# A change to a kernel

A Trainium2 kernel in Tile for eight cores. Each change is traced through the code before it is run; then its result is given, and at the end why.

## The inputs

From the reference program:

~~~python
kernel_name = 'mk_flamingo_gated_d1_seqx_r8_c4bdaf'
~~~

The reference program's inputs, by name, type and shape, before any split over the cores:

~~~text
x: bfloat16 [64, 64, 128]
ctx_1024: bfloat16 [64, 64, 128]
g_xattn: bfloat16 [1]
g_ffn: bfloat16 [1]
L0_ffn_shared_w1: bfloat16 [512, 128]
L0_ffn_shared_w2: bfloat16 [128, 512]
L0_ffn_experts_w1: bfloat16 [8, 512, 128]
L0_ffn_experts_w2: bfloat16 [8, 128, 512]
L0_ffn_gate_w: bfloat16 [8, 128]
~~~

## The kernel

This version passes the check below.

~~~python
import concourse.bass as bass
import concourse.tile as tile
from concourse import mybir
from concourse.replica_groups import get_dma_mask_from_physical, logical_to_physical_core_id
from concourse.libnrt import PhysicalAddress
F32 = mybir.dt.float32
BF16 = mybir.dt.bfloat16
ALU = mybir.AluOpType
ACT = mybir.ActivationFunctionType
ENG = mybir.EngineType
P = 128
NT = 4
BATCH = 64
NE = 8
NX = NE + 1
OWN = NE // 2
MINE = (1, 3, 5, 6)
MATE = (2, 4, 7, 8)
COLUMN = {e: c for c, e in enumerate(MINE + MATE)}
HID = 512
NJ = HID // P
LAG = 3
EPS = 1e-5
def input_shard_spec():
    return {
        "x": (("core_a", "core_b", "hbm"), None, None),
        "ctx_1024": (("core_a", "core_b", "hbm"), None, None),
        "L0_ffn_experts_w1": ("hbm", None, None),
        "L0_ffn_experts_w2": ("hbm", None, None),
    }
def kernel(tc, ins, outs):
    nc = tc.nc
    with (
        tc.sbuf_pool(name="const", bufs=1) as const,
        tc.sbuf_pool(name="work", bufs=1) as work,
        tc.sbuf_pool(name="hp", bufs=4) as hp,
        tc.psum_pool(name="pup", bufs=4) as pup,
        tc.psum_pool(name="pdn", bufs=3) as pdn,
        tc.psum_pool(name="ptr", bufs=1) as ptr,
    ):
        wT = [const.tile([P, 2, NJ, P], BF16, name=f"wT{e}") for e in range(NX)]
        recv = [work.tile([P, 8, P], BF16, name=f"recv{t}") for t in range(NT)]
        res = [work.tile([P, P], BF16, name=f"res{t}") for t in range(NT)]
        with tc.collective(replica_groups=[list(range(8))],
                           shared_outs=[r[:] for r in recv] + [wT[e][:] for e in MATE],
                           sems=2 * NT + OWN) as cc:
            with tc.manual_schedule(engines={ENG.PE, ENG.Activation, ENG.DVE, ENG.Pool, ENG.SP}):
                body(tc, nc, cc, ins, outs[0], const, work, hp, pup, pdn, ptr, wT, recv, res)
def body(tc, nc, cc, ins, out, const, work, hp, pup, pdn, ptr, wT, recv, res):
    xa = work.tile([P, NT, P], BF16, name="xa")
    ka = work.tile([P, NT, P], BF16, name="ka")
    xt = [xa[:, t] for t in range(NT)]
    kt = [ka[:, t] for t in range(NT)]
    gx = const.tile([P, 1], BF16, name="gx")
    gf = const.tile([P, 1], BF16, name="gf")
    gwt = const.tile([NE, P], BF16, name="gwt")
    rows = {n: ins[n].rearrange("b s d -> (b s) d").rearrange("(t p) d -> p t d", p=P) for n in ("x", "ctx_1024")}
    ew1 = ins["L0_ffn_experts_w1"].rearrange("e (p j) d -> p e j d", j=NJ)
    ew2 = ins["L0_ffn_experts_w2"].rearrange("e d h -> d e h")
    w1, w2 = {}, {}
    def load(which, first, n):
        dst, shape, name = ((w1, [P, n, NJ, P], "w1"), (w2, [P, n, HID], "w2"))[which]
        t = const.tile(shape, BF16, name=f"{name}_{first}")
        if first is None:
            src = (ins["L0_ffn_shared_w1"].rearrange("(p j) d -> p j d", j=NJ), ins["L0_ffn_shared_w2"][:, :])[which]
            nc.sync.dma_start(out=t[:, 0], in_=src)
            dst[0] = t[:, 0]
        else:
            nc.sync.dma_start(out=t[:], in_=(ew1[:, first:first + n], ew2[:, first:first + n])[which])
            for i in range(n):
                dst[MINE[first + i]] = t[:, i]
    nc.sync.dma_start(out=xa[:, 0:1], in_=rows["x"][:, 0:1])
    nc.scalar.dma_start(out=ka[:, 0:1], in_=rows["ctx_1024"][:, 0:1])
    nc.scalar.dma_start(out=ka[:, 1:], in_=rows["ctx_1024"][:, 1:])
    load(0, 0, 1)
    load(0, None, 1)
    load(1, 0, 1)
    nc.sync.dma_start(out=xa[:, 1:], in_=rows["x"][:, 1:])
    load(1, None, 1)
    load(0, 1, 1)
    load(1, 1, 1)
    nc.sync.dma_start(out=gwt[:], in_=ins["L0_ffn_gate_w"][:, :])
    load(0, 2, 2)
    load(1, 2, 2)
    nc.scalar.dma_start(out=gf[:], in_=ins["g_ffn"][:].partition_broadcast(P))
    nc.scalar.preload_act_table(ACT.Silu)
    ident = const.tile([P, P], BF16, name="ident")
    zero = const.tile([P, P], BF16, name="zero")
    mask = const.tile([P, P], F32, name="mask")
    perm = const.tile([NE, NE], BF16, name="perm")
    perms = const.tile([NE, 2 * NE], BF16, name="perms")
    mhalf = const.tile([P, 1], F32, name="mhalf")
    tg = const.tile([P, 3], F32, name="tg")
    nc.vector.memset(ident[:], 0.0)
    nc.vector.memset(zero[:], 0.0)
    nc.gpsimd.affine_select(out=ident[:], in_=ident[:], compare_op=ALU.not_equal, fill=1.0,
                            base=0, pattern=[[-1, P]], channel_multiplier=1)
    nc.vector.memset(mhalf[:], -0.5)
    nc.vector.memset(mask[:], 0.0)
    for k in range(0, P, BATCH):
        nc.vector.memset(mask[k:k + BATCH, k:k + BATCH], 1.0)
    nc.gpsimd.affine_select(out=mask[:], in_=mask[:], compare_op=ALU.is_ge, fill=0.0,
                            base=0, pattern=[[1, P]], channel_multiplier=-1)
    nc.gpsimd.dma_start(out=gx[:], in_=ins["g_xattn"][:].partition_broadcast(P))
    st, sps, aps, gtmp = {}, {}, {}, {}
    per_tile = lambda name, shape, dt: [work.tile(shape, dt, name=f"{name}{t}") for t in range(NT)]
    kT = per_tile("kT", [P, P], BF16)
    q = per_tile("q", [P, P], BF16)
    pT = per_tile("pT", [P, P], BF16)
    x1 = per_tile("x1_", [P, P], F32)
    xn = per_tile("xn", [P, P], BF16)
    xT = per_tile("xT", [P, P], BF16)
    acc = per_tile("acc", [P, P], F32)
    gates = per_tile("gates", [P, NE], F32)
    def copy(eng, dst, src):
        (eng.copy if eng is nc.scalar else eng.tensor_copy)(dst, src)
    def stats(src, t, tag):
        s6 = work.tile([P, 6], F32, name=f"s6{tag}{t}")
        mv = work.tile([P, 2], F32, name=f"mv{tag}{t}")
        rs = work.tile([P, 1], F32, name=f"rs{tag}{t}")
        nc.vector.bn_stats(s6[:], src)
        nc.vector.bn_aggr(mv[:], s6[:])
        nc.vector.tensor_scalar(rs[:], mv[:, 1:2], EPS, None, ALU.add)
        nc.gpsimd.tensor_tensor(rs[:], rs[:], mhalf[:], ALU.pow)
        st[tag, t] = mv, rs
    def norm(dst, src, t, tag):
        mv, rs = st[tag, t]
        nc.vector.tensor_scalar(dst, src, mv[:, 0:1], rs[:], ALU.subtract, ALU.mult)
    def warm(n):
        wps = pdn.tile([P, P], F32, name="dps")
        for _ in range(n):
            nc.tensor.matmul(wps[:], lhsT=zero[:], rhs=zero[:], start=True, stop=True)
    def prep(e, which, eng):
        tps = pup.tile([P, NJ, P], BF16, name="ups")
        src = w1[e] if which == 0 else w2[e].rearrange("d (p j) -> d j p", j=NJ)
        for j in range(NJ):
            nc.tensor.transpose(tps[:, j], src[:, j], ident[:])
        copy(eng, wT[e][:, which], tps[:])
    def keys(t, eng):
        kps = ptr.tile([P, P], BF16, name="tps")
        nc.tensor.transpose(kps[:], kt[t], ident[:])
        copy(eng, kT[t][:], kps[:])
    def scores(t):
        sps[t] = pdn.tile([P, P], F32, name="dps")
        nc.tensor.matmul(sps[t][:], lhsT=kT[t][:], rhs=kT[t][:], start=True, stop=True)
    def masked(t):
        nc.vector.tensor_tensor(pT[t][:], sps[t][:], mask[:], ALU.mult)
    def attend(t):
        aps[t] = pdn.tile([P, P], F32, name="dps")
        nc.tensor.matmul(aps[t][:], lhsT=ident[:], rhs=q[t][:], start=True, stop=False)
        nc.tensor.matmul(aps[t][:], lhsT=pT[t][:], rhs=q[t][:], start=False, stop=True)
    def residual(t):
        nc.vector.scalar_tensor_tensor(x1[t][:], aps[t][:], tg[:, 0:1], xt[t], ALU.mult, ALU.add)
    def transposed(t, eng):
        xps = ptr.tile([P, P], BF16, name="tps")
        nc.tensor.transpose(xps[:], xn[t][:], ident[:])
        copy(eng, xT[t][:], xps[:])
    def gate_rows():
        gps = ptr.tile([P, NE], F32, name="tps")
        nc.tensor.matmul(gps[:], lhsT=gwt[:], rhs=perm[:], start=True, stop=True)
        gwT = const.tile([P, NE], BF16, name="gwT")
        nc.scalar.copy(gwT[:], gps[:])
        gtmp["w"] = gwT
    def top2(t):
        lps = ptr.tile([P, NE], F32, name="tps")
        nc.tensor.matmul(lps[:], lhsT=xT[t][:], rhs=gtmp["w"][:], start=True, stop=True)
        lg = work.tile([P, NE], F32, name=f"lg{t}")
        m8 = work.tile([P, 8], F32, name=f"m8{t}")
        df = work.tile([P, 1], F32, name=f"df{t}")
        th = work.tile([P, 1], F32, name=f"th{t}")
        nc.vector.tensor_copy(lg[:], lps[:])
        nc.vector.max(m8[:], lg[:])
        nc.vector.tensor_tensor(df[:], m8[:, 0:1], m8[:, 1:2], ALU.subtract)
        nc.scalar.activation(th[:], df[:], ACT.Tanh, scale=0.5)
        gtmp[t] = lg, m8, th
    def softmax2(t):
        lg, m8, th = gtmp[t]
        ga = work.tile([P, 1], F32, name=f"ga{t}")
        gb = work.tile([P, 1], F32, name=f"gb{t}")
        t1 = work.tile([P, NE], F32, name=f"t1{t}")
        t2 = work.tile([P, NE], F32, name=f"t2{t}")
        wide = lambda a: a.broadcast_to([P, NE])
        v = nc.vector
        v.tensor_tensor(t1[:], lg[:], wide(m8[:, 0:1]), ALU.is_ge)
        v.tensor_tensor(ga[:], th[:], tg[:, 1:2], ALU.mult)
        v.tensor_tensor(t2[:], lg[:], wide(m8[:, 1:2]), ALU.is_ge)
        v.scalar_tensor_tensor(gb[:], ga[:], -0.5, tg[:, 2:3], ALU.mult, ALU.add)
        v.tensor_tensor(t1[:], t1[:], wide(ga[:]), ALU.mult)
        v.tensor_tensor(t2[:], t2[:], wide(gb[:]), ALU.mult)
        v.tensor_tensor(gates[t][:], t1[:], t2[:], ALU.add)
    def share(i):
        for arm in tc.SwitchCoreId([ENG.Pool], n=128):
            rank = arm.logical % 8
            half = rank % 2
            here, there = (logical_to_physical_core_id(arm.logical - rank + r) for r in (rank, rank ^ 1))
            if i == 0:
                nc.gpsimd.tensor_copy(perm[:], perms[:, OWN * half:OWN * half + NE])
            to = PhysicalAddress.from_phys(there, node_id=arm.node_id_4)
            cc.remote_dma(wT[MATE[i]][:], wT[MINE[i]][:], remote_sem=cc.sems[i], pid=to.pnc, routing_id=to.rid,
                          dma_engine_mask=get_dma_mask_from_physical(here, there))
            count = bin(get_dma_mask_from_physical(there, here)).count("1")
            cc.wait_inc(cc.sems[i], count, acquire=[wT[MATE[i]][:]])
    V, A = nc.vector, nc.scalar
    warm(20)
    stats(xt[0], 0, "a")
    for k in range(2):
        nc.gpsimd.tensor_copy(perms[:, k * NE:(k + 1) * NE], ident[0:NE, 0:NE])
    keys(0, V)
    warm(4)
    nc.scalar.activation(tg[:, 0:1], gx[:], ACT.Tanh)
    scores(0)
    norm(q[0][:], xt[0], 0, "a")
    prep(1, 0, A)
    masked(0)
    attend(0)
    residual(0)
    prep(0, 0, A)
    prep(1, 1, A)
    stats(x1[0][:], 0, "b")
    keys(1, V)
    prep(0, 1, A)
    scores(1)
    prep(3, 0, A)
    share(0)
    norm(xn[0][:], x1[0][:], 0, "b")
    transposed(0, V)
    stats(xt[1], 1, "a")
    nc.scalar.activation(tg[:, 1:2], gf[:], ACT.Tanh)
    nc.vector.tensor_scalar(tg[:, 2:3], tg[:, 1:2], 0.5, None, ALU.mult)
    steps = [(t, e) for t in range(NT) for e in range(NX)]
    hid, dps = {}, {}
    def up(k):
        t, e = steps[k]
        ups = pup.tile([P, NJ, P], F32, name="ups")
        for j in range(NJ):
            nc.tensor.matmul(ups[:, j], lhsT=wT[e][:, 0, j], rhs=xT[t][:], start=True, stop=True)
        hid[k] = hp.tile([P, NJ, P], BF16, name="hid")
        nc.scalar.activation(hid[k][:], ups[:], ACT.Silu)
    def down(k):
        t, e = steps[k]
        d = pdn.tile([P, P], F32, name="dps")
        for j in range(NJ):
            nc.tensor.matmul(d[:], lhsT=hid[k][:, j], rhs=wT[e][:, 1, j], start=(j == 0), stop=(j == NJ - 1))
        gate = tg[:, 1:2] if e == 0 else gates[t][:, COLUMN[e]:COLUMN[e] + 1]
        nc.vector.scalar_tensor_tensor((res if e == NX - 1 else acc)[t][:], d[:], gate,
                                       (x1 if e == 0 else acc)[t][:], ALU.mult, ALU.add)
    hooks = {k: [] for k in range(len(steps) + LAG)}
    for t in range(1, NT):
        z = NX * (t - 1)
        if t > 1:
            hooks[z] += [lambda t=t: keys(t, A), lambda t=t: stats(xt[t], t, "a")]
            hooks[z + 1] += [lambda t=t: scores(t)]
        hooks[z + 2] += [lambda t=t: norm(q[t][:], xt[t], t, "a"), lambda t=t: masked(t)]
        hooks[z + 3] += [lambda t=t: attend(t)]
        hooks[z + 4] += [lambda t=t: residual(t)]
        hooks[z + 5] += [lambda t=t: stats(x1[t][:], t, "b")]
        hooks[z + 7] += [lambda t=t: norm(xn[t][:], x1[t][:], t, "b")]
        hooks[z + 8] += [lambda t=t: transposed(t, A)]
    for t in range(NT):
        z = NX * t
        hooks[z + 1] += [lambda t=t: top2(t)]
        hooks[z + 3] += [lambda t=t: softmax2(t)]
    hooks[0] += [lambda: prep(3, 1, A), lambda: share(1)]
    hooks[1] = [gate_rows] + hooks[1] + [lambda: prep(MINE[2], 0, A)]
    hooks[2] += [lambda: prep(MINE[3], 0, A)]
    hooks[3] += [lambda: prep(MINE[2], 1, V), lambda: share(2)]
    hooks[4] += [lambda: prep(MINE[3], 1, A), lambda: share(3)]
    for k in range(len(steps) + LAG):
        for f in hooks[k]:
            f()
        if k < len(steps):
            up(k)
        if k >= LAG:
            down(k - LAG)
            if (k - LAG + 1) % NX == 0:
                gather(tc, nc, cc, out, recv, res, (k - LAG) // NX)
def gather(tc, nc, cc, out, recv, res, t):
    near, far = cc.sems[OWN + 2 * t:OWN + 2 * t + 2]
    ov = out.rearrange("b s d -> (b s) d").rearrange("(r t p) d -> t p r d", t=NT, p=P)[t]
    for arm in tc.SwitchCoreId([ENG.Pool, ENG.SP], n=128):
        rank = arm.logical % 8
        phys = [logical_to_physical_core_id(arm.logical - rank + r) for r in range(8)]
        engines = [0] + [get_dma_mask_from_physical(phys[r], phys[0]) for r in range(1, 8)]
        count = [bin(m).count("1") for m in engines]
        if rank == 0:
            cc.wait_entry_barrier(synchronizes=[recv[t][:]])
            nc.sync.dma_start(out=ov[:, 0], in_=res[t][:])
            cc.wait_inc(near, sum(count[1:4]), acquire=[recv[t][:, 1:4]])
            cc.wait_inc(far, sum(count[4:8]), acquire=[recv[t][:, 4:8]])
            nc.sync.dma_start(out=ov[:, 1:4], in_=recv[t][:, 1:4])
            nc.sync.dma_start(out=ov[:, 4:8], in_=recv[t][:, 4:8])
        else:
            root = PhysicalAddress.from_phys(phys[0], node_id=arm.node_id_4)
            cc.remote_dma(recv[t][:, rank], res[t][:], remote_sem=near if rank < 4 else far, pid=root.pnc,
                          routing_id=root.rid, dma_engine_mask=engines[rank])
~~~

## The check

Each version is built for the chip and then run in the instruction-level simulator with its race detector on. The run must end, and the outputs must be finite and agree with the reference within bounds. A version can fail by a data race, a semaphore race, a deadlock, NaN or inf, wrong values, a read of memory that it has not written, or a refusal by the build. The simulator fills memory that was never written with NaN and refuses most reads of bytes that still belong to an earlier tile. Tile gives a tile its slot at its first write; tiles of one tag take their slots in the order in which the code first writes them, while other ready work may be reordered; a deadlock over slots is found when the kernel is built.

## Change 1, to the kernel above

~~~diff
--- before.py
+++ after.py
@@ -19,7 +19,6 @@
 COLUMN = {e: c for c, e in enumerate(MINE + MATE)}
 HID = 512
 NJ = HID // P
-LAG = 3
 EPS = 1e-5
 def input_shard_spec():
     return {
@@ -102,7 +101,14 @@
     nc.gpsimd.affine_select(out=mask[:], in_=mask[:], compare_op=ALU.is_ge, fill=0.0,
                             base=0, pattern=[[1, P]], channel_multiplier=-1)
     nc.gpsimd.dma_start(out=gx[:], in_=ins["g_xattn"][:].partition_broadcast(P))
-    st, sps, aps, gtmp = {}, {}, {}, {}
+    def warm(n):
+        wps = pdn.tile([P, P], F32, name="dps")
+        for _ in range(n):
+            nc.tensor.matmul(wps[:], lhsT=zero[:], rhs=zero[:], start=True, stop=True)
+    for k in range(2):
+        nc.gpsimd.tensor_copy(perms[:, k * NE:(k + 1) * NE], ident[0:NE, 0:NE])
+    plan = Plan()
+    op, at = plan.op, plan.at
     per_tile = lambda name, shape, dt: [work.tile(shape, dt, name=f"{name}{t}") for t in range(NT)]
     kT = per_tile("kT", [P, P], BF16)
     q = per_tile("q", [P, P], BF16)
@@ -112,168 +118,202 @@
     xT = per_tile("xT", [P, P], BF16)
     acc = per_tile("acc", [P, P], F32)
     gates = per_tile("gates", [P, NE], F32)
-    def copy(eng, dst, src):
-        (eng.copy if eng is nc.scalar else eng.tensor_copy)(dst, src)
-    def stats(src, t, tag):
+    lg = per_tile("lg", [P, NE], F32)
+    m8 = per_tile("m8", [P, 8], F32)
+    df = per_tile("df", [P, 1], F32)
+    th = per_tile("th", [P, 1], F32)
+    ga = per_tile("ga", [P, 1], F32)
+    gb = per_tile("gb", [P, 1], F32)
+    t1 = per_tile("t1", [P, NE], F32)
+    t2 = per_tile("t2", [P, NE], F32)
+    gwT = const.tile([P, NE], BF16, name="gwT")
+    psum = {}
+    wide = lambda ap: ap.broadcast_to([P, NE])
+    V, A, G, T = nc.vector, nc.scalar, nc.gpsimd, nc.tensor
+    def copies(dst, name, dve, act):
+        return {"DVE": (dve, lambda: V.tensor_copy(dst, psum[name][:])),
+                "ACT": (act, lambda: A.copy(dst, psum[name][:]))}
+    def new(pool, name, shape, dt):
+        psum[name] = pool.tile(shape, dt, name={id(pup): "ups", id(pdn): "dps", id(ptr): "tps"}[id(pool)])
+        return psum[name]
+    def normalize(src, dst, t, tag, pri, dep, cost):
         s6 = work.tile([P, 6], F32, name=f"s6{tag}{t}")
         mv = work.tile([P, 2], F32, name=f"mv{tag}{t}")
         rs = work.tile([P, 1], F32, name=f"rs{tag}{t}")
-        nc.vector.bn_stats(s6[:], src)
-        nc.vector.bn_aggr(mv[:], s6[:])
-        nc.vector.tensor_scalar(rs[:], mv[:, 1:2], EPS, None, ALU.add)
-        nc.gpsimd.tensor_tensor(rs[:], rs[:], mhalf[:], ALU.pow)
-        st[tag, t] = mv, rs
-    def norm(dst, src, t, tag):
-        mv, rs = st[tag, t]
-        nc.vector.tensor_scalar(dst, src, mv[:, 0:1], rs[:], ALU.subtract, ALU.mult)
-    def warm(n):
-        wps = pdn.tile([P, P], F32, name="dps")
-        for _ in range(n):
-            nc.tensor.matmul(wps[:], lhsT=zero[:], rhs=zero[:], start=True, stop=True)
-    def prep(e, which, eng):
-        tps = pup.tile([P, NJ, P], BF16, name="ups")
-        src = w1[e] if which == 0 else w2[e].rearrange("d (p j) -> d j p", j=NJ)
-        for j in range(NJ):
-            nc.tensor.transpose(tps[:, j], src[:, j], ident[:])
-        copy(eng, wT[e][:, which], tps[:])
-    def keys(t, eng):
-        kps = ptr.tile([P, P], BF16, name="tps")
-        nc.tensor.transpose(kps[:], kt[t], ident[:])
-        copy(eng, kT[t][:], kps[:])
-    def scores(t):
-        sps[t] = pdn.tile([P, P], F32, name="dps")
-        nc.tensor.matmul(sps[t][:], lhsT=kT[t][:], rhs=kT[t][:], start=True, stop=True)
-    def masked(t):
-        nc.vector.tensor_tensor(pT[t][:], sps[t][:], mask[:], ALU.mult)
-    def attend(t):
-        aps[t] = pdn.tile([P, P], F32, name="dps")
-        nc.tensor.matmul(aps[t][:], lhsT=ident[:], rhs=q[t][:], start=True, stop=False)
-        nc.tensor.matmul(aps[t][:], lhsT=pT[t][:], rhs=q[t][:], start=False, stop=True)
-    def residual(t):
-        nc.vector.scalar_tensor_tensor(x1[t][:], aps[t][:], tg[:, 0:1], xt[t], ALU.mult, ALU.add)
-    def transposed(t, eng):
-        xps = ptr.tile([P, P], BF16, name="tps")
-        nc.tensor.transpose(xps[:], xn[t][:], ident[:])
-        copy(eng, xT[t][:], xps[:])
-    def gate_rows():
-        gps = ptr.tile([P, NE], F32, name="tps")
-        nc.tensor.matmul(gps[:], lhsT=gwt[:], rhs=perm[:], start=True, stop=True)
-        gwT = const.tile([P, NE], BF16, name="gwT")
-        nc.scalar.copy(gwT[:], gps[:])
-        gtmp["w"] = gwT
-    def top2(t):
-        lps = ptr.tile([P, NE], F32, name="tps")
-        nc.tensor.matmul(lps[:], lhsT=xT[t][:], rhs=gtmp["w"][:], start=True, stop=True)
-        lg = work.tile([P, NE], F32, name=f"lg{t}")
-        m8 = work.tile([P, 8], F32, name=f"m8{t}")
-        df = work.tile([P, 1], F32, name=f"df{t}")
-        th = work.tile([P, 1], F32, name=f"th{t}")
-        nc.vector.tensor_copy(lg[:], lps[:])
-        nc.vector.max(m8[:], lg[:])
-        nc.vector.tensor_tensor(df[:], m8[:, 0:1], m8[:, 1:2], ALU.subtract)
-        nc.scalar.activation(th[:], df[:], ACT.Tanh, scale=0.5)
-        gtmp[t] = lg, m8, th
-    def softmax2(t):
-        lg, m8, th = gtmp[t]
-        ga = work.tile([P, 1], F32, name=f"ga{t}")
-        gb = work.tile([P, 1], F32, name=f"gb{t}")
-        t1 = work.tile([P, NE], F32, name=f"t1{t}")
-        t2 = work.tile([P, NE], F32, name=f"t2{t}")
-        wide = lambda a: a.broadcast_to([P, NE])
-        v = nc.vector
-        v.tensor_tensor(t1[:], lg[:], wide(m8[:, 0:1]), ALU.is_ge)
-        v.tensor_tensor(ga[:], th[:], tg[:, 1:2], ALU.mult)
-        v.tensor_tensor(t2[:], lg[:], wide(m8[:, 1:2]), ALU.is_ge)
-        v.scalar_tensor_tensor(gb[:], ga[:], -0.5, tg[:, 2:3], ALU.mult, ALU.add)
-        v.tensor_tensor(t1[:], t1[:], wide(ga[:]), ALU.mult)
-        v.tensor_tensor(t2[:], t2[:], wide(gb[:]), ALU.mult)
-        v.tensor_tensor(gates[t][:], t1[:], t2[:], ALU.add)
-    def share(i):
-        for arm in tc.SwitchCoreId([ENG.Pool], n=128):
-            rank = arm.logical % 8
-            half = rank % 2
-            here, there = (logical_to_physical_core_id(arm.logical - rank + r) for r in (rank, rank ^ 1))
-            if i == 0:
-                nc.gpsimd.tensor_copy(perm[:], perms[:, OWN * half:OWN * half + NE])
-            to = PhysicalAddress.from_phys(there, node_id=arm.node_id_4)
-            cc.remote_dma(wT[MATE[i]][:], wT[MINE[i]][:], remote_sem=cc.sems[i], pid=to.pnc, routing_id=to.rid,
-                          dma_engine_mask=get_dma_mask_from_physical(here, there))
-            count = bin(get_dma_mask_from_physical(there, here)).count("1")
-            cc.wait_inc(cc.sems[i], count, acquire=[wT[MATE[i]][:]])
-    V, A = nc.vector, nc.scalar
-    warm(20)
-    stats(xt[0], 0, "a")
-    for k in range(2):
-        nc.gpsimd.tensor_copy(perms[:, k * NE:(k + 1) * NE], ident[0:NE, 0:NE])
-    keys(0, V)
-    warm(4)
-    nc.scalar.activation(tg[:, 0:1], gx[:], ACT.Tanh)
-    scores(0)
-    norm(q[0][:], xt[0], 0, "a")
-    prep(1, 0, A)
-    masked(0)
-    attend(0)
-    residual(0)
-    prep(0, 0, A)
-    prep(1, 1, A)
-    stats(x1[0][:], 0, "b")
-    keys(1, V)
-    prep(0, 1, A)
-    scores(1)
-    prep(3, 0, A)
-    share(0)
-    norm(xn[0][:], x1[0][:], 0, "b")
-    transposed(0, V)
-    stats(xt[1], 1, "a")
-    nc.scalar.activation(tg[:, 1:2], gf[:], ACT.Tanh)
-    nc.vector.tensor_scalar(tg[:, 2:3], tg[:, 1:2], 0.5, None, ALU.mult)
-    steps = [(t, e) for t in range(NT) for e in range(NX)]
-    hid, dps = {}, {}
-    def up(k):
-        t, e = steps[k]
-        ups = pup.tile([P, NJ, P], F32, name="ups")
-        for j in range(NJ):
-            nc.tensor.matmul(ups[:, j], lhsT=wT[e][:, 0, j], rhs=xT[t][:], start=True, stop=True)
-        hid[k] = hp.tile([P, NJ, P], BF16, name="hid")
-        nc.scalar.activation(hid[k][:], ups[:], ACT.Silu)
-    def down(k):
-        t, e = steps[k]
-        d = pdn.tile([P, P], F32, name="dps")
-        for j in range(NJ):
-            nc.tensor.matmul(d[:], lhsT=hid[k][:, j], rhs=wT[e][:, 1, j], start=(j == 0), stop=(j == NJ - 1))
-        gate = tg[:, 1:2] if e == 0 else gates[t][:, COLUMN[e]:COLUMN[e] + 1]
-        nc.vector.scalar_tensor_tensor((res if e == NX - 1 else acc)[t][:], d[:], gate,
-                                       (x1 if e == 0 else acc)[t][:], ALU.mult, ALU.add)
-    hooks = {k: [] for k in range(len(steps) + LAG)}
-    for t in range(1, NT):
-        z = NX * (t - 1)
-        if t > 1:
-            hooks[z] += [lambda t=t: keys(t, A), lambda t=t: stats(xt[t], t, "a")]
-            hooks[z + 1] += [lambda t=t: scores(t)]
-        hooks[z + 2] += [lambda t=t: norm(q[t][:], xt[t], t, "a"), lambda t=t: masked(t)]
-        hooks[z + 3] += [lambda t=t: attend(t)]
-        hooks[z + 4] += [lambda t=t: residual(t)]
-        hooks[z + 5] += [lambda t=t: stats(x1[t][:], t, "b")]
-        hooks[z + 7] += [lambda t=t: norm(xn[t][:], x1[t][:], t, "b")]
-        hooks[z + 8] += [lambda t=t: transposed(t, A)]
+        op(f"bn{tag}{t}", pri, [dep], DVE=(200, lambda: V.bn_stats(s6[:], src)))
+        op(f"ag{tag}{t}", pri, [f"bn{tag}{t}"], DVE=(75, lambda: V.bn_aggr(mv[:], s6[:])))
+        op(f"ep{tag}{t}", pri, [f"ag{tag}{t}"],
+           DVE=(70, lambda: V.tensor_scalar(rs[:], mv[:, 1:2], EPS, None, ALU.add)))
+        op(f"pw{tag}{t}", pri, [f"ep{tag}{t}"], POOL=(505, lambda: G.tensor_tensor(rs[:], rs[:], mhalf[:], ALU.pow)))
+        out_ = lambda eng: lambda: eng.tensor_scalar(dst, src, mv[:, 0:1], rs[:], ALU.subtract, ALU.mult)
+        op(f"nm{tag}{t}", pri, [f"pw{tag}{t}"], DVE=(cost, out_(V)), POOL=(763, out_(G)))
+    def chain(t, pri):
+        normalize(xt[t], q[t][:], t, "a", pri, "x0" if t == 0 else "x", 223)
+        op(f"kt{t}", pri, ["c0" if t == 0 else "c"], take="ptr", PE=(66, lambda: T.transpose(
+            new(ptr, f"kt{t}", [P, P], BF16)[:], kt[t], ident[:])))
+        op(f"kc{t}", pri, [f"kt{t}"], free="ptr", **copies(kT[t][:], f"kt{t}", 131, 158))
+        op(f"sc{t}", pri, [f"kc{t}"], take="pdn", PE=(66, lambda: T.matmul(
+            new(pdn, f"sc{t}", [P, P], F32)[:], lhsT=kT[t][:], rhs=kT[t][:], start=True, stop=True)))
+        op(f"mk{t}", pri, [f"sc{t}"], free="pdn",
+           DVE=(202, lambda: V.tensor_tensor(pT[t][:], psum[f"sc{t}"][:], mask[:], ALU.mult)))
+        def attend():
+            a = new(pdn, f"at{t}", [P, P], F32)
+            T.matmul(a[:], lhsT=ident[:], rhs=q[t][:], start=True, stop=False)
+            T.matmul(a[:], lhsT=pT[t][:], rhs=q[t][:], start=False, stop=True)
+        op(f"at{t}", pri, [f"mk{t}", f"nma{t}"], take="pdn", PE=(132, attend))
+        op(f"rs{t}", pri, [f"at{t}", "tgx"], free="pdn", DVE=(263, lambda: V.scalar_tensor_tensor(
+            x1[t][:], psum[f"at{t}"][:], tg[:, 0:1], xt[t], ALU.mult, ALU.add)))
+        normalize(x1[t][:], xn[t][:], t, "b", pri + 1, f"rs{t}", 256)
+        op(f"tr{t}", pri + 1, [f"nmb{t}"], take="ptr", PE=(66, lambda: T.transpose(
+            new(ptr, f"tr{t}", [P, P], BF16)[:], xn[t][:], ident[:])))
+        op(f"tc{t}", pri + 1, [f"tr{t}"], free="ptr", **copies(xT[t][:], f"tr{t}", 131, 158))
+    def router(t, pri):
+        op(f"lo{t}", pri, [f"tc{t}", "gwc"], take="ptr", PE=(25, lambda: T.matmul(
+            new(ptr, f"lo{t}", [P, NE], F32)[:], lhsT=xT[t][:], rhs=gwT[:], start=True, stop=True)))
+        op(f"lc{t}", pri, [f"lo{t}"], free="ptr", DVE=(73, lambda: V.tensor_copy(lg[t][:], psum[f"lo{t}"][:])))
+        op(f"mx{t}", pri, [f"lc{t}"], DVE=(77, lambda: V.max(m8[t][:], lg[t][:])))
+        op(f"df{t}", pri, [f"mx{t}"],
+           DVE=(70, lambda: V.tensor_tensor(df[t][:], m8[t][:, 0:1], m8[t][:, 1:2], ALU.subtract)))
+        op(f"th{t}", pri, [f"df{t}"], ACT=(94, lambda: A.activation(th[t][:], df[t][:], ACT.Tanh, scale=0.5)))
+        op(f"g1{t}", pri, [f"mx{t}"], DVE=(77, lambda: V.tensor_tensor(t1[t][:], lg[t][:], wide(m8[t][:, 0:1]), ALU.is_ge)))
+        op(f"g2{t}", pri, [f"mx{t}"], DVE=(77, lambda: V.tensor_tensor(t2[t][:], lg[t][:], wide(m8[t][:, 1:2]), ALU.is_ge)))
+        op(f"ga{t}", pri, [f"th{t}", "tgf"], DVE=(70, lambda: V.tensor_tensor(ga[t][:], th[t][:], tg[:, 1:2], ALU.mult)))
+        op(f"gb{t}", pri, [f"ga{t}", "tgh"], DVE=(70, lambda: V.scalar_tensor_tensor(
+            gb[t][:], ga[t][:], -0.5, tg[:, 2:3], ALU.mult, ALU.add)))
+        op(f"g3{t}", pri, [f"ga{t}", f"g1{t}"], DVE=(77, lambda: V.tensor_tensor(t1[t][:], t1[t][:], wide(ga[t][:]), ALU.mult)))
+        op(f"g4{t}", pri, [f"gb{t}", f"g2{t}"], DVE=(77, lambda: V.tensor_tensor(t2[t][:], t2[t][:], wide(gb[t][:]), ALU.mult)))
+        op(f"g5{t}", pri, [f"g3{t}", f"g4{t}"], DVE=(77, lambda: V.tensor_tensor(gates[t][:], t1[t][:], t2[t][:], ALU.add)))
+    def prep(e, which, pri):
+        n = f"w{which}_{e}"
+        def four():
+            tps = new(pup, n, [P, NJ, P], BF16)
+            src = w1[e] if which == 0 else w2[e].rearrange("d (p j) -> d j p", j=NJ)
+            for j in range(NJ):
+                T.transpose(tps[:, j], src[:, j], ident[:])
+        op("p" + n, pri, [n], take="pup", PE=(264, four))
+        op("e" + n, pri, ["p" + n], free="pup", **copies(wT[e][:, which], n, 331, 478))
+    def share(i, pri):
+        def send():
+            for arm in tc.SwitchCoreId([ENG.Pool], n=128):
+                rank = arm.logical % 8
+                half = rank % 2
+                here, there = (logical_to_physical_core_id(arm.logical - rank + r) for r in (rank, rank ^ 1))
+                if i == 0:
+                    nc.gpsimd.tensor_copy(perm[:], perms[:, OWN * half:OWN * half + NE])
+                to = PhysicalAddress.from_phys(there, node_id=arm.node_id_4)
+                cc.remote_dma(wT[MATE[i]][:], wT[MINE[i]][:], remote_sem=cc.sems[i], pid=to.pnc, routing_id=to.rid,
+                              dma_engine_mask=get_dma_mask_from_physical(here, there))
+                count = bin(get_dma_mask_from_physical(there, here)).count("1")
+                cc.wait_inc(cc.sems[i], count, acquire=[wT[MATE[i]][:]])
+        e = MINE[i]
+        op(f"sh{i}", pri, [f"ew0_{e}", f"ew1_{e}"] + ([f"sh{i - 1}"] if i else []), POOL=(500, send))
+        for which in range(2):
+            op(f"ew{which}_{MATE[i]}", pri, [f"sh{i}"], DMA=(1500, lambda: None))
+    def expert(t, e):
+        k = NX * t + e
+        pri = 10 * k
+        def up():
+            u = new(pup, f"up{k}", [P, NJ, P], F32)
+            for j in range(NJ):
+                T.matmul(u[:, j], lhsT=wT[e][:, 0, j], rhs=xT[t][:], start=True, stop=True)
+        def silu():
+            psum[f"h{k}"] = hp.tile([P, NJ, P], BF16, name="hid")
+            A.activation(psum[f"h{k}"][:], psum[f"up{k}"][:], ACT.Silu)
+        def down():
+            d = new(pdn, f"dn{k}", [P, P], F32)
+            for j in range(NJ):
+                T.matmul(d[:], lhsT=psum[f"h{k}"][:, j], rhs=wT[e][:, 1, j], start=(j == 0), stop=(j == NJ - 1))
+        def combine():
+            gate = tg[:, 1:2] if e == 0 else gates[t][:, COLUMN[e]:COLUMN[e] + 1]
+            V.scalar_tensor_tensor((res if e == NX - 1 else acc)[t][:], psum[f"dn{k}"][:], gate,
+                                   (x1 if e == 0 else acc)[t][:], ALU.mult, ALU.add)
+        op(f"up{k}", pri, [f"tc{t}", f"ew0_{e}"] + ([f"up{k - 1}"] if k else []), take="pup", PE=(264, up))
+        op(f"si{k}", pri, [f"up{k}"], free="pup", take="hid", ACT=(478, silu))
+        op(f"dn{k}", pri + 25, [f"si{k}", f"ew1_{e}"] + ([f"dn{k - 1}"] if k else []),
+           take="pdn", free="hid", PE=(264, down))
+        op(f"cb{k}", pri + 25, [f"dn{k}"] + ([f"cb{k - 1}", f"g5{t}"] if e else [f"rs{t}", "tgf"]),
+           free="pdn", DVE=(263, combine))
+    for name, ns in ARRIVALS.items():
+        at(name, ns)
+    warm(18)
+    chain(0, -900)
+    op("tgx", -900, ["gx"], ACT=(94, lambda: A.activation(tg[:, 0:1], gx[:], ACT.Tanh)))
+    op("tgf", -5, ["gf"], ACT=(94, lambda: A.activation(tg[:, 1:2], gf[:], ACT.Tanh)))
+    op("tgh", -4, ["tgf"], DVE=(70, lambda: V.tensor_scalar(tg[:, 2:3], tg[:, 1:2], 0.5, None, ALU.mult)))
+    op("gwp", -40, ["gwt", "sh0"], take="ptr", PE=(25, lambda: T.matmul(
+        new(ptr, "gwp", [P, NE], F32)[:], lhsT=gwt[:], rhs=perm[:], start=True, stop=True)))
+    op("gwc", -40, ["gwp"], free="ptr", DVE=(73, lambda: V.tensor_copy(gwT[:], psum["gwp"][:])))
+    for n, e in enumerate((1, 0, 3, 5, 6)):
+        for which in range(2):
+            prep(e, which, (-700, -690, -600, -8, 2)[n])
+    for i, pri in enumerate((-650, -550, -7, 3)):
+        share(i, pri)
     for t in range(NT):
-        z = NX * t
-        hooks[z + 1] += [lambda t=t: top2(t)]
-        hooks[z + 3] += [lambda t=t: softmax2(t)]
-    hooks[0] += [lambda: prep(3, 1, A), lambda: share(1)]
-    hooks[1] = [gate_rows] + hooks[1] + [lambda: prep(MINE[2], 0, A)]
-    hooks[2] += [lambda: prep(MINE[3], 0, A)]
-    hooks[3] += [lambda: prep(MINE[2], 1, V), lambda: share(2)]
-    hooks[4] += [lambda: prep(MINE[3], 1, A), lambda: share(3)]
-    for k in range(len(steps) + LAG):
-        for f in hooks[k]:
-            f()
-        if k < len(steps):
-            up(k)
-        if k >= LAG:
-            down(k - LAG)
-            if (k - LAG + 1) % NX == 0:
-                gather(tc, nc, cc, out, recv, res, (k - LAG) // NX)
+        if t:
+            chain(t, NX * 10 * (t - 1) + 20)
+        router(t, NX * 10 * t + 6)
+        for e in range(NX):
+            expert(t, e)
+        op(f"out{t}", -1000, [f"cb{NX * t + NX - 1}"],
+           POOL=(400, lambda t=t: gather(tc, nc, cc, out, recv, res, t)))
+    plan.emit({"pup": 4, "pdn": 3, "ptr": 1, "hid": 4}, warm)
+ARRIVALS = {"x0": 2260, "c0": 2800, "x": 5220, "c": 3830, "gx": 4200, "gf": 4300, "gwt": 6400,
+            "w0_1": 3160, "w0_0": 4200, "w1_1": 4670, "w1_0": 5560, "w0_3": 5980, "w1_3": 6380,
+            "w0_5": 7260, "w0_6": 7270, "w1_5": 8060, "w1_6": 8070}
+LATENCY = {"PE": 200, "DVE": 130, "ACT": 140, "POOL": 110, "DMA": 0}
+class Plan:
+    def __init__(self):
+        self.ops, self.done = {}, {}
+    def op(self, name, pri, deps, take=None, free=None, **engines):
+        self.ops[name] = (pri, len(self.ops), deps, take, free, engines)
+    def at(self, name, ns):
+        self.done[name] = (ns, "DMA")
+    def emit(self, slots, warm):
+        clock = {}
+        slots = {p: [0] * n for p, n in slots.items()}
+        todo, last, freed = dict(self.ops), 0, {}
+        first_up = False
+        while todo:
+            best = None
+            for name, (pri, seq, deps, take, free, engines) in todo.items():
+                if any(d not in self.done for d in deps):
+                    continue
+                ready = max((self.done[d][0] + LATENCY[self.done[d][1]] for d in deps), default=0)
+                if take:
+                    if not slots[take]:
+                        continue
+                    ready = max(ready, min(slots[take]) + 100)
+                for eng, (ns, fn) in engines.items():
+                    start = max(ready, 0 if eng == "DMA" else clock.get(eng, 0))
+                    cand = (start, pri, start + ns, seq, eng, name)
+                    if best is None or self.better(cand, best):
+                        best = cand
+            start, pri, end, seq, eng, name = best
+            _, _, deps, take, free, engines = todo.pop(name)
+            if take:
+                slots[take].remove(min(slots[take]))
+            if free:
+                slots[free].append(end + LATENCY[eng])
+            if name == "up0":
+                first_up = True
+            if eng == "PE" and not first_up:
+                n = int((start - max(clock.get("PE", 0), 2700) - 60) // 66)
+                if n > 0:
+                    warm(n)
+            if eng != "DMA":
+                clock[eng] = end
+            self.done[name] = (end, eng)
+            engines[eng][1]()
+    @staticmethod
+    def better(a, b):
+        if a[4] == b[4] and a[5] != b[5]:
+            if a[1] < b[1] and a[0] <= b[0] + 30:
+                return True
+            if b[1] < a[1] and b[0] <= a[0] + 30:
+                return False
+        elif a[5] == b[5]:
+            return a[2] < b[2]
+        return a[0] < b[0] or (a[0] == b[0] and a[1:4] < b[1:4])
 def gather(tc, nc, cc, out, recv, res, t):
     near, far = cc.sems[OWN + 2 * t:OWN + 2 * t + 2]
     ov = out.rearrange("b s d -> (b s) d").rearrange("(r t p) d -> t p r d", t=NT, p=P)[t]
~~~

### Trace

1. Hunks in order.
 - Hunk 1 removes `LAG`.
 - Hunk 2 removes the dicts `st, sps, aps, gtmp`, moves `warm` (tag "dps") and the `perms` copies up, and creates `Plan`.
 - Hunk 3 creates `lg`, `m8`, `df`, `th`, `ga`, `gb`, `t1`, `t2` and `gwT` up front. It turns each helper into `op(...)` entries with dependencies, costs and slot takes, and replaces the hook loop by `plan.emit({"pup": 4, "pdn": 3, "ptr": 1, "hid": 4}, warm)`. It also adds `ARRIVALS`, `LATENCY` and `Plan`. `gather` is unchanged.

2. Names. `LAG` was used only in the removed hook loops and `gather` does not use it. `Plan`, `ARRIVALS` and `LATENCY` are module names, bound before `body` runs. The closures take `t`, `e`, `i`, `n`, `k` from their own helper's frame, and the `gather` lambda, made in a loop, binds `lambda t=t`. No late binding.

3. Do op names collide? `pw{tag}{t}` gives `pwa0`; `"p" + n` gives `pw0_1`. `g1{t}` gives g10 to g13 and `g2{t}` g20 to g23. The psum keys `w0_1`, `h5`, `up5` and `dn5` differ. Every external dependency (x0, c0, x, c, gx, gf, gwt and ten weights for e in 1, 0, 3, 5, 6) is a key of `ARRIVALS`. No name is missing.

4. Emission order is program order, so a missing edge would put a read before its write.
 - Chain: `at` waits for `mk` (pT) and `nma` (q); `rs` waits for `at` and `tgx`; the second `normalize` waits for `rs{t}`; `tr` for `nmb`; `tc` for `tr`.
 - Router: `lo` waits for `tc` and `gwc`; `ga` for `th` and `tgf`; `gb` for `ga` and `tgh`; `g3` for `ga` and `g1`; `g5` for both products.
 - `perm` is written only inside share 0, and `gwp` lists "sh0".
 - Expert: `up` lists `ew0_e` and `tc`, `dn` lists `ew1_e` and `si`. `cb` lists `g5{t}` and the previous `cb` for e>0, or `rs{t}` and `tgf` for e=0. Every read follows its writer.

5. Sums by hand. k=0 writes acc[0] from x1[0] with gate `tg[:, 1:2]`. k=1 uses `gates[0]` column COLUMN[1]=0 and acc[0]. k=8 writes res[0]; then `out0` lists cb8. k=17 ends tile 1, and k=35 lists cb34 and writes res[3], then `out3`. The expert order per tile is still 0 to 8, so the sum order is unchanged.

6. Can `emit` find nothing and unpack None?
 - ptr holders are released by `kc`, `tc`, `lc` or `gwc`, which need no further PSUM.
 - pup: a prep is freed by its own copy. An `up` is freed by `si`, which needs hid; hid is freed by `dn`, which needs `ew1_e` and pdn. Could pup fill with ups while `ew1_5` still needs a pup slot? `up7` needs sh2, which needs `ew1_5`, so only up5 and up6 can run ahead; pup has four slots.
 - pdn: could three `dn` tiles wait on `g5{t}` while `at{t}` wants a slot? `up` of tile t lists `tc{t}`, which comes after `at{t}`, so `at{t}` is already past. `g5{t}` needs only ptr and sh0, and `up2` itself needs sh0. No cycle.

7. Does the build find a slot deadlock? Each take happens in `emit` only with a counted free slot, and the freeing reader has been emitted earlier. Tile gives a slot at first write, in code order per tag, from a free pool. `new(...)` is called directly before its first write, so the emission order is itself a feasible run. A fixed order per engine and per tag with counted slots cannot then jam by running in another interleaving. A tile held long, such as dn1 waiting for g50, is counted as held.

8. `warm` inside `emit` takes a "dps" tile that the count does not include. Could it come when three pdn tiles await readers not yet emitted? If the current op itself takes pdn, at most two are held and the warm tile, which has no reader, goes into the third. For other ops, the plan before up0 runs:
 - kt0 2800–2866, kc0 3066–3197, prep w0_1 3160–3424, sc0 3424–3490;
 - nma0 3610–3833, mk0 3833–4035, at0 4165–4297, rs0 4497–4760;
 - sc1 about 4561, sc2 about 5191, kt3 about 5291, mk1 emitted about 5292.
 
 At the gap before `pw1_0` (5357 to 5560, n = 2) only sc2 is held. sc3 comes near 5800, and mk2 and mk3 follow on DVE. at1 needs nma1, whose pow waits on Pool behind sh0 (about 5775–6275) and pwb0 (to about 6780), so it falls near 7700. up0 falls near 7800, after which `first_up` stops warming. Three held tiles at a warm are not reached.

9. Engines and operands. `nm` may go to Pool: its operands `xt`, `x1`, `mv`, `rs`, `q` and `xn` are all SBUF. The Trainium skill's PSUM page bars GpSimd from PSUM, and no POOL entry reads `psum`. `gwc` moves to DVE, reading fp32 PSUM and writing bf16 SBUF. `V.scalar_tensor_tensor` and the mask multiply take one PSUM tensor each, within that page's limit of one for VectorE. All operands of the `op` entries start at partition 0.

10. PSUM. The tags keep 4+3+1 banks. Each `up` writes four disjoint column ranges in one bank with `start=True`. By the zero-region rule this clears bits and not data, and no range accumulates further. The two `attend` matmuls and the four `down` matmuls run uninterrupted inside one fn, in separate tiles. Tile orders each bank's reader after its writer.

11. Cross-core. Share i uses `cc.sems[i]` once, sends `wT[MINE[i]]` after both copies (deps `ew0_e`, `ew1_e`), and then waits. Both mates send before they wait, and `sh{i-1}` keeps the order. Could rank 0's Pool block in a gather before rank 1 has its weights? `out0` needs cb8, hence `ew0_8`, hence sh3, so all four sends precede any gather. Reads of `wT[MATE]` are emitted after the wait with `acquire`, whatever time 1500 ns guesses. Each gather keeps its own near and far pair.

12. The costs and arrivals only choose an order, and a wrong guess costs time because Tile places the waits. SBUF holds the same named tiles as before.

13. Weighing: no fault was met. The riskiest new access is the uncounted `warm` tile in "dps", closed by `if eng == "PE" and not first_up:` together with the at most two held pdn tiles in that span. Next is the reordered PSUM slot use, closed by `if not slots[take]: continue`. Some doubt remains over the hand-simulated plan. The forecast is that the version passes.

Verdict before the run: it passes the check (chance of passing: 84 in 100).

### Result

The version deadlocked.

~~~text
concourse.bass_interp.DeadlockException: Deadlock detected!
Tile dps_762 (needed by I-763, InstMatmult from kernel.py::107) is waiting for a slot of tag 'dps' (without tag= or offset=, a tile's tag is its name) of pool 'pdn' (bufs=3); all of that tag's slots are held by dps_334, dps_349, dps_751.
If the tiles on a line above must be live at the same time, raise bufs= for their tag or give some of them another tag.
Core 0, ins I-765, InstMatmult from kernel.py::192 deadlocked waiting for instruction I-763, InstMatmult from kernel.py::107 to start in instruction I-765
Core 0, ins I-766, InstMatmult from kernel.py::192 deadlocked waiting for instruction I-765, InstMatmult from kernel.py::192 to start in instruction I-766
Core 0, ins I-767, InstMatmult from kernel.py::192 deadlocked waiting for instruction I-766, InstMatmult from kernel.py::192 to start in instruction I-767
Core 0, ins I-771, InstMatmult from kernel.py::243 deadlocked waiting for instruction I-768, InstMatmult from kernel.py::192 to start in instruction I-771
Core 0, ins I-773, InstTensorCopy from kernel.py::135 deadlocked waiting for instruction I-766, InstMatmult from kernel.py::192 to complete in instruction I-773
Core 0, ins I-773, InstTensorCopy from kernel.py::135 deadlocked waiting for instruction I-768, InstMatmult from kernels/t
~~~

## Trying a fix

The warm matmul I-763 (kernel.py::107) needs dps_762, while dps_334, dps_349 and dps_751 fill pdn. The transposes I-765 to I-768 (line 192, a prep) queue behind it on PE. Recounting the plan makes the holders sc1, sc2 and sc3, and the prep pw1_3. ew1_1 takes DVE 5292–5623, then agb0, tgh, bna1 and epb0 run to 6038, and ew1_0 to 6369; step 8 had mk1 at 5292. aga1 goes first, so mk1 starts at 6444. pw0_3 ends at 6245, so the gap before 6380 gives n = 1. That `warm(n)` precedes every mask that would free a slot, and `emit` never counts its tile. A repair must warm only while pdn has a counted free slot. All eight banks are used, so an extra tile has no room.

~~~diff
--- before.py
+++ after.py
@@ -299,5 +299,5 @@
             if eng == "PE" and not first_up:
                 n = int((start - max(clock.get("PE", 0), 2700) - 60) // 66)
-                if n > 0:
+                if n > 0 and slots["pdn"]:
                     warm(n)
             if eng != "DMA":
~~~

The test runs after the current operation's own take, so a nonempty list means one slot whose reader is already emitted. The warm tile can use it and is released by its own matmuls, with no reader needed. The plan's clocks and order stay as they were, and the other tags are counted. The remaining risk is a second fault that the build stopped short of showing, in the shares or the gathers; their edges held in steps 4 and 11, so a pass is likely. Chance of passing: 88 in 100.

The patched version passed the check.

The pass confirms that the uncounted `warm` tile was the fault and that the plan has no other slot deadlock. The hand-run times, and so the identities `sc1`, `sc2` and `sc3`, remain a recount that no run printed. Two of the times given before the run are wrong. `pw0_3` ends at 6244, not 6245, which still gives n = 1. `mk1` does not start at 6444: `ew0_3` is ready then with priority -600 and takes VectorE. By the same recount `epa1`, `nmb0` and `gwc` also precede `mk1` there. The patch cures the fault for the check and adds no ordering. It gives up the filler matmuls in gaps where `slots["pdn"]` is empty. The patched version was not run on a chip.

## Why change 1 failed

The check's text and the message give the rule: a tag has `bufs` slots, and a tile gets one at its first write, in code order per tag. A slot whose holder's reader comes later in the code can still serve the tile in between if that reader can go first on its own engine. Here, by the recount, it cannot: `mk1` stands behind `gwc` on VectorE, `gwc` reads the matmul of `gwp` (I-771, line 243), and that matmul stands behind the warm matmul on TensorE. A non-empty `slots["pdn"]` leaves at most two such holders. Before the change, `warm(20)` and `warm(4)` both stood ahead of `scores(0)`, the first `dps` tile with a reader.

On a chip. The build stops while the instructions are being ordered, so no program exists and nothing reaches a chip.

The trace in hindsight. Step 8 failed. It named the right tile, then closed with "Three held tiles at a warm are not reached" after working out a single warm. Its times for `at1`, `sc3` and `up0` ("near 7700", "near 5800", "near 7800") were given without running the selection through `better`. The one warm that it worked out is wrong as well. For `ew1_1`, `better` takes the engine with the earlier end, VectorE at 5623 against ScalarE at 5635, and the priority of -700 then beats that of `mk1`, 20. So "only sc2 is held" is false: `sc1` and `sc2` are both held at the gap before `pw1_0`, and `sc3` joins them before the next filler. The code showed the gap without any times: `if n > 0:` has no test of `slots["pdn"]`, and an op that takes `pup` or `ptr` may follow a warm while that list is empty.

Step 7's "the emission order is itself a feasible run" holds only for counted tiles, so the uncounted one voids it. Step 12's "a wrong guess costs time" is false too, since those numbers decide which tiles are held at a warm. Step 13's "at most two" repeats step 8. In the patched version that bound comes from the test in the code and no longer from estimated times.

To carry over. When a hand-written scheduler counts slots of a pool, check that every allocation from that pool passes through the count; a filler tile placed by estimated gaps needs a test for a free slot, or a slot of its own, which a hand simulation of the times does not replace.
